# A change to a kernel

A Trainium2 kernel in raw Bass. Each change is traced through the code before it is run; then its result is given, and at the end why.

## The reference

~~~python
import numpy as np
import jax
import jax.numpy as jnp
def _softmax(x, axis=-1):
    return jax.nn.softmax(x, axis=axis)
def _gelu(x):
    return jax.nn.gelu(x, approximate=True)
def _silu(x):
    return jax.nn.silu(x)
def _sigmoid(x):
    return jax.nn.sigmoid(x)
def _layernorm(x, axis=-1, eps=1e-05):
    m = jnp.mean(x, axis=axis, keepdims=True)
    v = jnp.var(x, axis=axis, keepdims=True)
    return (x - m) / jnp.sqrt(v + eps)
def _scatter_add(tgt, idx, src, axis=0):
    return tgt.at[idx].add(src)
def _segment_sum(src, seg, n):
    return jax.ops.segment_sum(src, seg, n)
kernel_name = 'mk_macaron_d1_jaxref_r8_d07b52'
def setup_inputs(seed: int=0):
    np.random.seed(seed)
    _w = jnp.asarray
    def _L0_attn_setup():
        import jax, jax.numpy as jnp
        import numpy as np
        import math
        DIM = 128
        NUM_HEADS = 16
        BATCH = 2
        SEQ = 256
        def _get_attention_slopes(n):
            def pow2_slopes(n):
                start = 2 ** (-2 ** (-(math.log2(n) - 3)))
                return [start * start ** i for i in range(n)]
            if math.log2(n).is_integer():
                return pow2_slopes(n)
            c = 2 ** math.floor(math.log2(n))
            return pow2_slopes(c) + _get_attention_slopes(2 * c)[0::2][:n - c]
        key = jax.random.key(seed)
        k1, k2, k3 = jax.random.split(key, 3)
        x = jax.random.normal(k1, (BATCH, SEQ, DIM), dtype=jnp.float32)
        w_qkv = jax.random.normal(k2, (DIM, 3 * DIM), dtype=jnp.float32) / np.sqrt(DIM)
        w_proj = jax.random.normal(k3, (DIM, DIM), dtype=jnp.float32) / np.sqrt(DIM)
        return {'x': x, 'w_qkv': w_qkv, 'w_proj': w_proj}
    _L0_attn_in = _L0_attn_setup()
    def _L0_ffn_setup():
        import jax, jax.numpy as jnp
        import numpy as np
        D_MODEL = 128
        HIDDEN = 256
        E_ROUTED = 14
        E_SHARED = 2
        TOP_K = 2
        EPS = 1e-09
        RMS_EPS = 1.1920929e-07
        def _ffn(xn, rw, W1, W2):
            ms = jnp.mean(xn * xn, axis=-1, keepdims=True)
            h = xn * jax.lax.rsqrt(ms + RMS_EPS) * rw
            return jax.nn.silu(h @ W1) @ W2
        key = jax.random.key(seed)
        ks = jax.random.split(key, 9)
        B, T = (2, 128)
        x = jax.random.normal(ks[0], (B, T, D_MODEL), dtype=jnp.float32)
        router_w = jax.random.normal(ks[1], (D_MODEL, E_ROUTED), dtype=jnp.float32) * 0.006
        rms_w = jnp.ones((E_ROUTED, D_MODEL), dtype=jnp.float32)
        w1 = jax.random.normal(ks[2], (E_ROUTED, D_MODEL, HIDDEN), dtype=jnp.float32) * 0.02
        w2 = jax.random.normal(ks[3], (E_ROUTED, HIDDEN, D_MODEL), dtype=jnp.float32) * 0.02
        rms_w_s = jnp.ones((E_SHARED, D_MODEL), dtype=jnp.float32)
        w1_s = jax.random.normal(ks[4], (E_SHARED, D_MODEL, HIDDEN), dtype=jnp.float32) * 0.02
        w2_s = jax.random.normal(ks[5], (E_SHARED, HIDDEN, D_MODEL), dtype=jnp.float32) * 0.02
        return {'x': x, 'router_w': router_w, 'rms_w': rms_w, 'w1': w1, 'w2': w2, 'rms_w_s': rms_w_s, 'w1_s': w1_s, 'w2_s': w2_s}
    _L0_ffn_in = _L0_ffn_setup()
    _d = {'L0_attn_x': _L0_attn_in['x'], 'L0_attn_w_qkv': _L0_attn_in['w_qkv'], 'L0_attn_w_proj': _L0_attn_in['w_proj'], 'L0_ffn_router_w': _L0_ffn_in['router_w'], 'L0_ffn_rms_w': _L0_ffn_in['rms_w'], 'L0_ffn_w1': _L0_ffn_in['w1'], 'L0_ffn_w2': _L0_ffn_in['w2'], 'L0_ffn_rms_w_s': _L0_ffn_in['rms_w_s'], 'L0_ffn_w1_s': _L0_ffn_in['w1_s'], 'L0_ffn_w2_s': _L0_ffn_in['w2_s']}
    _x0 = _d['L0_attn_x']
    _d['L0_attn_x'] = jax.random.normal(jax.random.fold_in(jax.random.key(seed), 1), (4, 1024, 128), dtype=_x0.dtype)
    del _x0
    return _d
def reference(L0_attn_x, L0_attn_w_qkv, L0_attn_w_proj, L0_ffn_router_w, L0_ffn_rms_w, L0_ffn_w1, L0_ffn_w2, L0_ffn_rms_w_s, L0_ffn_w1_s, L0_ffn_w2_s):
    def _L0_attn_ref(x, w_qkv, w_proj):
        import jax, jax.numpy as jnp
        import numpy as np
        import math
        DIM = 128
        NUM_HEADS = 16
        BATCH = 2
        SEQ = 256
        def _get_attention_slopes(n):
            def pow2_slopes(n):
                start = 2 ** (-2 ** (-(math.log2(n) - 3)))
                return [start * start ** i for i in range(n)]
            if math.log2(n).is_integer():
                return pow2_slopes(n)
            c = 2 ** math.floor(math.log2(n))
            return pow2_slopes(c) + _get_attention_slopes(2 * c)[0::2][:n - c]
        B, N, D = x.shape
        H = NUM_HEADS
        Dh = D // H
        qkv = x @ w_qkv
        q, k, v = jnp.split(qkv, 3, axis=-1)
        split_heads = lambda t: t.reshape(B, N, H, Dh).transpose(0, 2, 1, 3)
        q, k, v = (split_heads(q), split_heads(k), split_heads(v))
        scale = Dh ** (-0.5)
        att = jnp.einsum('bhnd,bhmd->bhnm', q, k) * scale
        slopes = jnp.asarray(_get_attention_slopes(H), dtype=att.dtype)
        pos_bias = slopes[None, :, None, None] * jnp.arange(N, dtype=att.dtype)[None, None, None, :]
        att = att + pos_bias
        big_neg = jnp.finfo(att.dtype).min
        causal = jnp.tril(jnp.ones((N, N), dtype=bool))[None, None]
        att = jnp.where(causal, att, big_neg)
        att = jax.nn.softmax(att, axis=-1)
        out = jnp.einsum('bhnm,bhmd->bhnd', att, v)
        out = out.transpose(0, 2, 1, 3).reshape(B, N, D)
        return out @ w_proj
    def _L0_ffn_ref(x, router_w, rms_w, w1, w2, rms_w_s, w1_s, w2_s):
        import jax, jax.numpy as jnp
        import numpy as np
        D_MODEL = 128
        HIDDEN = 256
        E_ROUTED = 14
        E_SHARED = 2
        TOP_K = 2
        EPS = 1e-09
        RMS_EPS = 1.1920929e-07
        def _ffn(xn, rw, W1, W2):
            ms = jnp.mean(xn * xn, axis=-1, keepdims=True)
            h = xn * jax.lax.rsqrt(ms + RMS_EPS) * rw
            return jax.nn.silu(h @ W1) @ W2
        B, T, D = x.shape
        N = B * T
        xf = x.reshape(N, D)
        gates = jax.nn.softmax(xf @ router_w, axis=-1)
        top_v, top_i = jax.lax.top_k(gates, TOP_K)
        masked = jnp.zeros_like(gates).at[jnp.arange(N)[:, None], top_i].set(top_v)
        masked = masked / (masked.sum(axis=-1, keepdims=True) + EPS)
        routed = jax.vmap(lambda rw_, W1_, W2_: _ffn(xf, rw_, W1_, W2_))(rms_w, w1, w2)
        routed_out = jnp.einsum('end,ne->nd', routed, masked)
        shared = jax.vmap(lambda rw_, W1_, W2_: _ffn(xf, rw_, W1_, W2_))(rms_w_s, w1_s, w2_s).sum(0)
        return (routed_out + shared).reshape(B, T, D)
    x = L0_attn_x
    x = x + 0.5 * _L0_ffn_ref(_layernorm(x, axis=-1), L0_ffn_router_w, L0_ffn_rms_w, L0_ffn_w1, L0_ffn_w2, L0_ffn_rms_w_s, L0_ffn_w1_s, L0_ffn_w2_s)
    x = x + _L0_attn_ref(_layernorm(x, axis=-1), L0_attn_w_qkv, L0_attn_w_proj)
    x = x + 0.5 * _L0_ffn_ref(_layernorm(x, axis=-1), L0_ffn_router_w, L0_ffn_rms_w, L0_ffn_w1, L0_ffn_w2, L0_ffn_rms_w_s, L0_ffn_w1_s, L0_ffn_w2_s)
    return x
_drawn_inputs = setup_inputs
def setup_inputs(seed=0):
    import zlib
    import numpy as np
    out = dict(_drawn_inputs(seed))
    spreads = {'L0_ffn_rms_w': (1.0, 0.6), 'L0_ffn_rms_w_s': (1.0, 0.6)}
    factors = {}
    for name, (base, spread) in spreads.items():
        noise = np.random.default_rng([zlib.crc32(name.encode()), seed]).standard_normal(out[name].shape)
        drawn = base * np.exp(spread * noise) if base else spread * noise
        out[name] = jnp.asarray(drawn.astype(out[name].dtype))
    for name, factor in factors.items():
        out[name] = (out[name] * factor).astype(out[name].dtype)
    return out
~~~

## The kernel

This version passes the check below. Parts that the changes do not touch are left out, as marked.

~~~python
import math
from contextlib import ExitStack
import concourse.bass as bass
import numpy as np
from concourse import mybir
from concourse.alu_op_type import AluOpType as ALU
F32 = mybir.dt.float32
BF16 = mybir.dt.bfloat16
U32 = mybir.dt.uint32
I32 = mybir.dt.int32
ACT = mybir.ActivationFunctionType
AXX = mybir.AxisListType.X
P = 128
BATCH, SEQ, D = 4, 1024, 128
HEADS, DH = 16, 8
# ... lines 16 to 19 left out
TILES = BATCH * SEQ // P
BT = SEQ // P
CT = 4
# ... lines 23 to 33 left out
PAIRS = (RTILES + 1) // 2
RTILES = 2 * PAIRS
RS = 16
# ... lines 37 to 41 left out
MOVE_SEMS = 2
SCATTERS, GATHERS = (0, 1, 4, 5), (2, 3, 6, 7)
GH = 4
UNITS = HEADS // GH
PARTS = 3
# ... lines 47 to 52 stand in the diff
STEPS = [(jt, max(HALF * ih, P * jt), HALF * (ih + 1) - max(HALF * ih, P * jt), ih)
         for ih in range(2) for jt in range(4 * (ih + 1))]
NS = len(STEPS)
LAST_OF_HALF = {0: 3, 1: NS - 1}
def first_pass_banks():
    banks = []
    for it in range(BT):
        if it >= 4:
            banks += [([(h, it, 0, HALF)], 0) for h in range(GH)]
        width = P * (it % 4 + 1)
        each = {1: 4, 2: 2, 3: 1, 4: 1}[it % 4 + 1]
        for h0 in range(0, GH, each):
# ... lines 65 to 69 left out
AHEAD = 8
EARLY = sum(BANKS_IN[AHEAD:])
assert sum(BANKS_IN) == NB
def banks_at(s):
    if s < AHEAD:
        first = EARLY + sum(BANKS_IN[:s])
        return range(first, first + BANKS_IN[s]), 1
    first = sum(BANKS_IN[AHEAD:s])
    return range(first, first + BANKS_IN[s]), 2
STEP_ORDER = [
    "b s0 b s1 b u w",
    "b s0 b s1 b u w",
    "b s0 b s1 b u w",
    "b s0 b s1 b u w",
    "b s0 b s1 b u w b",
    "b s0 b s1 b u w b",
    "b s0 b s1 b u w",
    "b s0 b s1 b u w",
    "b s0 b s1 u w",
    "b s0 b s1 b u w",
    "b s0 b s1 b u w b",
    "b s0 b s1 b u w",
]
TURN = 6
FIRST_STEPS = [(0, 0, s) for s in range(TURN)]
# ... lines 95 to 100 stand in the diff
        at.append("o1")
    if s == 7:
        at.append("o0")
    if s == 8:
        at.append("max")
    if g == 0 and 2 <= s <= 5:
        at.append(("att0", "att1", "proj0", "proj1")[s - 2])
    if g == 1 and s in (3, 4, 5, 6, 9, 10, 11):
        at.append({3: "xn0", 4: "xn1", 5: "q0", 6: "q1", 9: "k0", 10: "k1", 11: "v0"}[s])
    if g == 2 and s == 0:
        at.append("v1")
    return at
NEXT_BATCHS = ("xn0", "xn1", "q0", "q1", "k0", "k1", "v0", "v1")
START = [(0, 0, 0, n) for n in (*NEXT_BATCHS, "max")]
USES = [(db, g, s, n) for db, g, s in BODY_STEPS for n in uses_at(g, s)]
LAST_BATCHS = {(1, 3): "t0", (1, 4): "t1", (1, 5): "t2", (1, 6): "t3", (1, 9): "l0", (1, 10): "l1",
               (2, 3): "t4", (2, 4): "t5", (2, 9): "rank0", (3, 8): "att0", (3, 9): "proj0"}
USES_LAST = [(db, g, s, n) for db, g, s in LAST_STEPS
             for n in (*uses_at(g, s), *([LAST_BATCHS[g, s]] if not db and (g, s) in LAST_BATCHS else []))
             if n not in NEXT_BATCHS and (g, s, n) != (UNITS - 1, 8, "max")]
END = [(1, 0, 1, "o1"), (1, 0, 3, "att1"), (1, 0, 5, "proj1")]
def numbered(uses, g, s, db=0):
    return [(i, n) for i, (d, ug, us, n) in enumerate(uses) if (d, ug, us) == (db, g, s)]
def three_in_turn():
# ... lines 125 to 129 left out
    holder[2] = ("use", len(START) - 1)
    turn = 0
    for b0, span, uses in ((0, FIRST_STEPS, []), *[(b, BODY_STEPS, USES) for b in range(BATCH - 1)],
                           (BATCH - 1, LAST_STEPS, USES_LAST)):
        last = span is LAST_STEPS
        for db, g, s in span:
            todo, ahead = banks_at(s)
            todo = [] if last and g + ahead >= UNITS else list(todo)
            apart = last and g >= 2
            for what in STEP_ORDER[s].split():
                if what == "b" and todo:
                    fills = [("bank", ((b0 + db) * UNITS + g + ahead) * NB + todo.pop(0))]
                elif what == "u":
                    fills = [("use", len(START) + b0 * len(USES) + i) for i, _ in numbered(uses, g, s, db)]
                else:
                    fills = []
                for fill in fills:
                    if apart:
                        slot[fill] = 2 if fill[0] == "use" else fill[1] % 2
                    else:
                        slot[fill] = turn
# ... lines 151 to 162 left out
STATS_PAIRS = [10, 14]
# ... lines 164 to 172 left out
FIRST_HEADS, OTHER_HEADS = range(0, GH), range(GH, HEADS)
# ... lines 174 to 191 left out
STATS_AT = [7, 8, 9, 10]
NORM_TILES = BT // len(STATS_AT)
NORMED_IN = [3, 3, 2]
ROWS_STATS_AT = [0, 4, 5, 6]
def build(nc, x, x_rows, w_qkv, w_proj, router_w, rms_w, w1, w2, rms_w_s, w1_s, w2_s, alibi, out):
    ctx = ExitStack()
    with ctx:
        def sb(name, shape, dt=F32):
            return ctx.enter_context(nc.sbuf_tensor(name, shape, dt))
        def sem(name):
            return ctx.enter_context(nc.semaphore(name))
# ... lines 203 to 211 left out
        ident = sb("ident", [P, P])
        identb = sb("identb", [P, P], BF16)
        maskb = sb("maskb", [P, P], BF16)
        experts_row = sb("experts_row", [P, E_ROUTED])
# ... lines 216 to 221 stand in the diff
        rstd = sb("rstd", [P, GT])
        ms = sb("ms", [P, GT])
        rr = sb("rr", [P, TILES])
        mva = sb("mva", [P, BT, 2])
# ... lines 226 to 252 left out
        region_a = sb("region_a", [P, 4, SEQ])
        region_b = sb("region_b", [P, 4, SEQ])
        region_c = sb("region_c", [P, 4, SEQ])
        taken = [0]
        def table(*dims, rows=P):
            at = taken[0]
            taken[0] += int(np.prod(dims))
            assert taken[0] <= 4 * SEQ
            flat = region_a[0:rows, :, :].rearrange("p a n -> p (a n)")[:, at:taken[0]]
# ... lines 262 to 272 left out
        ended = table(RTILES, E_ROUTED, rows=1)
# ... lines 274 to 295 left out
        assert taken[0] + 2 * CHUNK <= 4 * SEQ
        more_rows = more_xT.rearrange("p (t d) -> p t d", d=D)
        w12c = [region_c[:, i, :].rearrange("p (a f) -> p a f", a=2) for i in range(WEIGHTS)]
        qp_f = sb("qp", [P, PARTS * SEQ // 2])
        qp = qp_f[:, :].bitcast(BF16).rearrange("p (c n) -> p c n", n=SEQ)
        kp_f = sb("kp", [P, PARTS * SEQ // 2])
        kp = kp_f[:, :].bitcast(BF16).rearrange("p (c n) -> p c n", n=SEQ)
        vaug = sb("vaug", [P, BT, HEADS, VW])
        oT = [sb(f"oT{i}", [P, HALF]) for i in range(2)]
        xT_homes = [[kp_f[:, 0:CHUNK], kp_f[:, CHUNK:2 * CHUNK], *mid, xT2[0][:, :], xT2[1][:, :],
                     oT[0][:, :], oT[1][:, :]]
# ... lines 307 to 315 stand in the diff
        nmax1 = sb("nmax_late_keys", [P, GH, 4])
        mrest = sb("mrest", [GH * BT, P])
        mp = sb("mp", [GH * BT, PARTS, P], BF16)
        rden = sb("rden", [P, 4, GH])
        al = region_c[:, 0, :]
        al_rest = vaug[:, :, :, :].rearrange("p t h c -> p (t h c)")[:, 0:SEQ]
        ap = qp
        sorted_x = [nc.dram_tensor(f"sorted_x{i}", [RTILES * P, D], F32, kind="Internal").ap()
                    for i in range(GROUPS)]
        sorted_y = [nc.dram_tensor(f"sorted_y{i}", [RTILES * P, D], F32, kind="Internal").ap()
                    for i in range(GROUPS)]
        q_scr = nc.dram_tensor("q_scr", [5, DH, HEADS, SEQ], BF16, kind="Internal").ap()
        k_scr = nc.dram_tensor("k_scr", [PARTS, DH, HEADS, SEQ], BF16, kind="Internal").ap()
        a_scr = nc.dram_tensor("a_scr", [PARTS, HEADS, SEQ], BF16, kind="Internal").ap()
        m_scr = nc.dram_tensor("m_scr", [2, PARTS, GH, BT, P], BF16, kind="Internal").ap()
# ... lines 331 to 346 left out
        s_x = [sem(f"x_loaded{i}") for i in range(BATCH)]
# ... lines 348 to 391 left out
        s_rr = sem("a_rstd")
        s_xn = sem("a_normed")
        s_use = sem("a_shared_bank_filled")
        s_free = sem("a_shared_bank_read")
# ... lines 396 to 401 stand in the diff
        s_rows = [sem(f"a_rows_loaded{g}") for g in range(UNITS)]
        s_mp = sem("a_max_parts")
        s_mw = sem("a_max_written")
        s_mrow = sem("a_max_rows")
        s_va = sem("a_values_ready")
        s_b1 = sem("a_first_pass_bank")
# ... lines 408 to 413 stand in the diff
        s_oz = sem("a_output_bank_zeroed")
        s_out = sem("result_written")
        def use_bank(i):
            return ps_in_turn[SLOT.get(("use", i), 2)]
        block = ctx.enter_context(nc.Block())
        @block.sync
        def _(sp):
            def load_batch(b):
                sp.dma_start(xs[:, b * BT:(b + 1) * BT, :], x[:, b * BT:(b + 1) * BT, :]).then_inc(s_x[b], 16)
            sp.dma_start(al[0:HEADS, :], alibi).then_inc(s_al, 16)
            for b in range(GT // BT):
                load_batch(b)
            for dst, src in ((wr[:, :], router_w),
# ... lines 427 to 430 left out
                sp.dma_start(dst, src).then_inc(s_wsh, 16)
            for b in range(GT // BT, BATCH):
                load_batch(b)
            def fill(i):
                for at in range(0, RTILES, TILES):
                    n = min(TILES, RTILES - at)
                    sp.dma_start(sorted_x[i][at * P:(at + n) * P, :], x_rows[0:n * P, :]).then_inc(s_fill[i], 16)
            fill(0)
            for dst, src in ((w1s[:, 0:E_ROUTED, :], w1.rearrange("e d f -> d e f")),
                             *[(w2s[:, 0:E_ROUTED, c, :], w2[:, c * P:(c + 1) * P, :].rearrange(
                                 "e p d -> p e d")) for c in range(2)]):
                sp.dma_start(dst, src).then_inc(s_wrt, 16)
            fill(1)
            for dst, src in ((wqkv[:, :], w_qkv), (wproj[:, :], w_proj)):
                sp.dma_start(dst, src).then_inc(s_wat, 16)
            def constant_rows():
                sp.wait_ge(s_c, 1)
                for g in range(UNITS - 1):
                    for rows in (qs[g][TERMS:PASS1_ROWS], ks[g][PASS1_ROWS:PASS2_ROWS]):
# ... lines 450 to 455 stand in the diff
                sp.wait_ge(s_alw, 16)
                for g in range(UNITS - 1):
                    bias_rows(g)
            def bias_rows(g):
                sp.dma_start(ks[g][TERMS:PASS1_ROWS, :, :],
                             a_scr[:, g * GH:(g + 1) * GH, :]).then_inc(s_alr, 16)
            def write_queries(b, heads=range(HEADS)):
                sp.wait_ge(s_parts, 2 * b + 1)
                rows, h = slice(heads[0] * DH, (heads[-1] + 1) * DH), slice(heads[0], heads[-1] + 1)
                for c in range(5):
                    sp.dma_start(q_scr[c, :, h, :].rearrange("d h n -> h d n"), qp[rows, c % PARTS, :]
                                 ).then_inc(s_pw, 16)
            def write_keys(b, heads=range(HEADS)):
                sp.wait_ge(s_parts, 2 * b + 2)
                rows, h = slice(heads[0] * DH, (heads[-1] + 1) * DH), slice(heads[0], heads[-1] + 1)
                for c in range(PARTS):
                    sp.dma_start(k_scr[c, :, h, :].rearrange("d h n -> h d n"), kp[rows, c, :]
                                 ).then_inc(s_pw, 16)
            def write_parts(b):
                write_queries(b)
                write_keys(b)
                sp.wait_ge(s_pw, 128 * b + 256)
            def load_block(g, a, dst, src):
                rows = slice(a * PARTS * DH, (a + 1) * PARTS * DH)
                sp.dma_start(dst[rows, :, :], src[:, :, g * GH:(g + 1) * GH, :].rearrange(
                    "c d h n -> (c d) h n")).then_inc(s_rows[g], 16)
            def load_rows(g, queries=True, keys=True):
                for a in range(PARTS):
                    if queries:
                        load_block(g, a, qs[g], q_scr[a:a + PARTS])
                    if keys:
                        load_block(g, a, ks[g], k_scr)
            def max_rows(b, g):
                u = b * UNITS + g
                sp.wait_ge(s_mp, u + 1)
                sp.dma_start(m_scr[g % 2].rearrange("c h t p -> (h t) c p"), mp[:, :, :]).then_inc(s_mw, 16)
                sp.wait_ge(s_mw, 16 * u + 16)
                sp.dma_start(qs[g][PASS1_ROWS:PASS2_ROWS, :, :],
                             m_scr[g % 2].rearrange("c h t p -> c h (t p)")).then_inc(s_mrow, 16)
            def rows_of(b, g, before):
                sp.wait_ge(s_pv, 2 + (before * UNITS + g + 1) * NS)
                load_rows(g)
            def pairs(f):
                o = ffn[f]
                def load(q):
                    r, k = q // PAIRS, q % PAIRS
                    if k == 0:
                        for s, count in moved(MOVES * SCATTERS[GROUPS * f + r], MOVES):
                            sp.wait_ge(s, count)
                    if q >= 2:
                        sp.wait_ge(o.pt, q - 1)
                    rows = sorted_x[r].rearrange("(j t p) d -> j p t d", p=P, t=2)
                    sp.dma_start(xld[q % 2][:, :, :], rows[k]).then_inc(o.xl[q % 2], 16)
# ... lines 509 to 514 left out
            sp.wait_ge(s_pw, 16 * 5)
            load_rows(0, keys=False)
            sp.wait_ge(s_pw, 128)
            load_rows(0, queries=False)
            write_queries(0, OTHER_HEADS)
            write_keys(0, OTHER_HEADS)
# ... lines 521 to 532 stand in the diff
                max_rows(b, 1)
                max_rows(b, 2)
                write_parts(b + 1)
                rows_of(b + 1, 0, b)
                max_rows(b, 3)
# ... lines 538 to 541 left out
            for g in range(1, UNITS):
                max_rows(BATCH - 1, g)
            pairs(1)
            for t in range(0, TILES, BLOCK):
                sp.wait_ge(ffn[1].add, t // BLOCK + 1)
                sp.wait_ge(ffn[1].acc, t // CT + 1)
                sp.dma_start(out[:, t:t + BLOCK, :], xs[:, t:t + BLOCK, :]).then_inc(s_out, 16)
            sp.wait_ge(s_out, 16 * (TILES // BLOCK))
        @block.gpsimd
        def _(pool):
            nc.gpsimd.memset(ident[:, :], 0.0)
            pool.drain()
            nc.gpsimd.affine_select(out=ident[:, :], in_=ident[:, :], compare_op=ALU.not_equal, fill=1.0,
                                    base=0, pattern=[[-1, P]], channel_multiplier=1)
# ... lines 556 to 560 left out
            nc.gpsimd.memset(one[:, :], 1.0)
# ... lines 562 to 565 left out
            nc.gpsimd.iota(experts_row[:, :], pattern=[[1, E_ROUTED]], base=0, channel_multiplier=0,
                           allow_small_or_imprecise_dtypes=True)
            nc.gpsimd.iota(hundreds[:, :], pattern=[[P, GT]], base=0, channel_multiplier=0,
                           allow_small_or_imprecise_dtypes=True)
            nc.gpsimd.iota(tiles_row[:, :], pattern=[[1, RTILES]], base=0, channel_multiplier=0,
                           allow_small_or_imprecise_dtypes=True)
            pool.drain()
            nc.gpsimd.affine_select(out=identb[:, :], in_=identb[:, :], compare_op=ALU.not_equal, fill=1.0,
                                    base=0, pattern=[[-1, P]], channel_multiplier=1)
            nc.gpsimd.affine_select(out=tri[:, :], in_=tri[:, :], compare_op=ALU.is_gt, fill=0.0,
                                    base=0, pattern=[[1, P]], channel_multiplier=-1)
            nc.gpsimd.memset(go_on[:, :, 0:1], 0.0)
            nc.gpsimd.affine_select(out=maskb[:, :], in_=maskb[:, :], compare_op=ALU.is_ge, fill=MASKED,
                                    base=0, pattern=[[-1, P]], channel_multiplier=1)
# ... lines 580 to 601 left out
            def ffn_norms(f, batches):
                o = ffn[f]
                for b in batches:
# ... lines 605 to 610 left out
                    for c in chunks:
                        for t in range(c * CT, (c + 1) * CT):
                            nc.gpsimd.tensor_scalar(xh_tile(f, t), xs[:, t, :], mv[:, t, 0:1], rr[:, t:t + 1],
                                                    ALU.subtract, ALU.mult)
                        pool.drain().then_inc(o.xh2, 1)
            def keep_pace(f, r, move):
# ... lines 617 to 623 left out
                elif f and move < PACED:
                    pool.wait_ge(s_pv, 2 + (BATCH * UNITS - 1) * NS + SCATTER_STEP + move // 2)
# ... lines 626 to 656 left out
            def split(src, parts, tmp, n):
                nc.gpsimd.tensor_tensor(parts[:n, 0, :], src[:n, :], one[:n, :].to_broadcast([n, SEQ]), ALU.mult)
                pool.drain()
                nc.gpsimd.tensor_tensor(tmp[:n, :], src[:n, :], parts[:n, 0, :], ALU.subtract)
                pool.drain()
                nc.gpsimd.tensor_copy(parts[:n, 1, :], tmp[:n, :])
# ... lines 663 to 685 stand in the diff
            def pool_adds():
                pool.wait_ge(ffn[0].acc, CHUNKS)
                for i in range(DVE_PARTS, TOP_K * BLOCKS):
                    j, k = i // TOP_K, i % TOP_K
                    for s, count in moved(MOVES * GATHERS[1] + TOP_K * BLOCK * j, TOP_K * BLOCK):
                        pool.wait_ge(s, count)
                    for t in range(BLOCK * j, BLOCK * (j + 1)):
                        nc.gpsimd.tensor_scalar(got_rows(0, 1, k, t), got_rows(0, 1, k, t),
                                                gates[1][:, k, t:t + 1], None, ALU.mult)
                    pool.drain()
                    for t in range(BLOCK * j, BLOCK * (j + 1)):
                        rows = xs[:, GT + t, :]
                        nc.gpsimd.tensor_tensor(rows, rows, got_rows(0, 1, k, t), ALU.add)
                    pool.drain()
                pool.drain().then_inc(s_padd, 1)
            ffn_norms(0, range(BATCH))
            scatter(0, 0)
            scatter(0, 1)
# ... lines 704 to 709 stand in the diff
            pool.wait_ge(s_free, 1 + len(START) - 1)
# ... lines 711 to 722 stand in the diff
                gather(1, r)
        @block.scalar
        def _(act):
            def transposed(f, i):
                o = ffn[f]
# ... lines 728 to 732 left out
            def run_ffn(f, prologue=False):
# ... lines 734 to 740 left out
                if f:
                    silu(0)
                    use(BATCH - 1, len(START) + (BATCH - 1) * len(USES) + len(USES_LAST), 1, "att1")
# ... lines 744 to 771 left out
                def store(q):
                    act.wait_ge(o.ye, 2 + q + 1)
                    rows = sorted_y[q // PAIRS].rearrange("(j t p) d -> j p t d", p=P, t=2)
                    act.dma_start(rows[q % PAIRS], ysb[q % 2][:, :, :]).then_inc(o.ys[q % 2], 16)
# ... lines 776 to 798 left out
            def first_keys():
                act.wait_ge(s_parts, 2)
                act.wait_ge(s_pw, 16 * 5)
                rows = slice(FIRST_HEADS[0] * DH, (FIRST_HEADS[-1] + 1) * DH)
                for c in range(PARTS):
                    act.dma_start(k_scr[c, :, FIRST_HEADS[0]:FIRST_HEADS[-1] + 1, :].rearrange("d h n -> h d n"),
                                  kp[rows, c, :]).then_inc(s_pw, 16)
            def use(b, base, i, name):
# ... lines 807 to 811 left out
                act.wait_ge(s_use, base + i + 1)
                if name[:-1] == "q" and b is not None:
                    act.wait_ge(s_parts, 2 * b + 2)
                if name == "v0" and b is not None:
                    act.wait_ge(s_va, BT * b + BT)
# ... lines 817 to 829 left out
                ins.then_inc(s_free, 1)
            def output(u, ih):
                act.wait_ge(s_pv, 2 + u * NS + LAST_OF_HALF[ih] + 1)
                nc.scalar.activation(oT[ih][:, :], ps_o, ACT.Copy).then_inc(s_ot, 1)
            def steps(b0, span, uses, last=False):
                base = len(START) + b0 * len(USES)
                before = []
                for db, g, s in span:
                    b = b0 + db
                    u = b * UNITS + g
                    jt, i0, w, ih = STEPS[s]
                    for pair in range(2):
                        n = u * 2 * NS + 2 * s + pair
                        act.wait_ge(s_s, n + 1)
                        if pair == 0:
                            act.wait_ge(s_pv, u * NS + s + 1)
                        nc.scalar.activation(pT[s % 2][pair][:, :, 0:w], ps_s[pair][:, :, 0:w],
                                             ACT.Exp).then_inc(s_e, 1)
# ... lines 848 to 870 left out
        def _(dve):
# ... lines 872 to 877 left out
            dve.drain().then_inc(s_free, 1)
# ... lines 879 to 926 left out
            def add_part(f, r, i):
# ... lines 928 to 931 left out
                for t in range(BLOCK * j, BLOCK * (j + 1)):
                    rows = xs[:, r * GT + t, :]
# ... lines 934 to 937 left out
            def dispatch(f):
# ... lines 939 to 998 left out
                def place(r, part):
# ... lines 1000 to 1013 left out
                    if part == 1:
                        ins = nc.vector.tensor_tensor(flat(rank), flat(rank), before, ALU.add)
                        if (f, r) == (1, 0):
                            ins.then_inc(s_free, 1)
# ... lines 1018 to 1065 left out
            def run_ffn(f, choose, place, choose_tiles, prologue=False):
# ... lines 1067 to 1069 left out
                def add_shared(c, n):
                    dve.drain()
                    dve.wait_ge(o.used, RING + n)
                    rows = xs[:, c * CT:(c + 1) * CT, :]
                    summed = ps_o if f == 0 and n > late else ps_y[0]
                    nc.vector.scalar_tensor_tensor(rows, summed.rearrange("p (t d) -> p t d", t=CT), 0.5,
                                                   rows, ALU.mult, ALU.add).then_inc(o.acc, 1)
# ... lines 1077 to 1132 left out
                for q in range(ROUTED):
# ... lines 1134 to 1138 left out
                    if prologue and k in STATS_PAIRS:
                        at = STATS_PAIRS.index(k) * BT // len(STATS_PAIRS)
# ... lines 1141 to 1177 left out
            def reduce_bank(u, parity, n):
                pieces, half = BANKS[n]
                h0, it, _, w = pieces[0]
# ... lines 1181 to 1191 left out
            def use(b, base, i, g, name, u_next):
# ... lines 1193 to 1195 left out
                dve.wait_ge(s_use, base + i + 1)
                if name[:-1] == "l":
                    tiles = slice(BT * int(name[-1]), BT * int(name[-1]) + BT)
                    nc.vector.tensor_tensor(
# ... lines 1200 to 1202 left out
                        ).then_inc(s_free, 1)
# ... lines 1204 to 1206 left out
                elif name == "max":
# ... lines 1208 to 1212 left out
                    nc.vector.tensor_tensor(mrest[:, :], m, mp[:, 0, :], ALU.subtract).then_inc(s_free, 1)
# ... lines 1214 to 1218 left out
                elif name[0] == "o":
# ... lines 1220 to 1224 left out
                    nc.vector.tensor_tensor(
# ... lines 1226 to 1228 left out
                        ALU.mult).then_inc(s_free, 1)
                else:
                    rows = xs[:, bass.ds(b * BT + 4 * int(name[-1]), 4), :]
                    nc.vector.tensor_tensor(rows, ps_m.rearrange("p (t d) -> p t d", t=4), rows,
                                            ALU.add).then_inc(s_free, 1)
            def first_parts(kind, part):
                src, parts = (qf, qp) if kind == "q" else (kf, kp)
                if part == 0:
                    if kind == "q":
                        dve.wait_ge(s_alw, 16)
                    dve.wait_ge(s_free, [u[3] for u in START].index(kind + "1") + 2)
# ... lines 1240 to 1249 left out
            def steps(b0, span, uses, last=False):
                base = len(START) + b0 * len(USES)
                before = []
                for db, g, s in span:
# ... lines 1254 to 1267 left out
                    if g == 0 and s in STATS_AT and not last:
                        at = STATS_AT.index(s) * NORM_TILES
# ... lines 1270 to 1348 left out
        def _(pe):
# ... lines 1350 to 1368 left out
            def logits(f, c):
# ... lines 1370 to 1373 left out
                for t in range(CT):
                    at = (c * CT + t) * RS
# ... lines 1376 to 1397 left out
            def run_ffn(f, prologue=False):
# ... lines 1399 to 1470 left out
                def pair_hidden(q):
# ... lines 1472 to 1474 left out
                    for half in range(2):
                        for a in range(2):
                            at = (2 * half + a) * P
# ... lines 1478 to 1481 left out
                def pair_products(q):
                    pe.wait_ge(o.ye, q + 1)
                    pe.wait_ge(o.u, RING + shared + q + 1)
                    for a in range(2):
                        for half in range(2):
                            at = (2 * half + a) * P
                            last = mm(ps_y[q % 2][:, a * D:(a + 1) * D], uu[q % 2][:, at:at + P],
# ... lines 1489 to 1496 left out
                for q in range(ROUTED):
# ... lines 1498 to 1510 left out
                    if prologue and q - PAIRS in PROLOGUE_PAIRS:
                        i = PROLOGUE_PAIRS.index(q - PAIRS)
                        use(0, 0, i, START[i][3], 0, 0)
# ... lines 1514 to 1518 left out
                for m in range(late_units if f else HOLE_UNITS):
                    if prologue and m < PROLOGUE_LATE:
                        i = len(PROLOGUE_PAIRS) + m
                        use(0, 0, i, START[i][3], 0, 0)
# ... lines 1523 to 1525 left out
            def wait_read(held_by):
# ... lines 1527 to 1529 left out
                else:
                    pe.wait_ge(s_free, 1 + n + 1)
            def first_pass(u, b, g, n):
                pieces, half = BANKS[n]
# ... lines 1534 to 1540 stand in the diff
                for j, (h, it, j0, w) in enumerate(pieces):
                    dst = ps_in_turn[SLOT["bank", u * NB + n]][:, j * w:(j + 1) * w]
                    diagonal = j0 + w == (it + 1) * P
                    last = mm(dst, qs[g][0:PASS1_ROWS, h, it * P:(it + 1) * P],
                              ks[g][0:PASS1_ROWS, h, j0:j0 + w], start=True, stop=not diagonal)
# ... lines 1546 to 1560 stand in the diff
                jt, i0, w, ih = STEPS[s]
                if jt == 0:
                    pe.wait_ge(s_ot, 2 * u + ih + 1)
# ... lines 1564 to 1569 stand in the diff
                              start=(jt == 0), stop=(s == LAST_OF_HALF[ih]))
                last.then_inc(s_pv, 1)
            def use(b, base, i, name, u, g):
                kind, j = (name, 0) if name == "max" else (name[:-1], int(name[-1]))
                cols = slice(512 * j, 512 * (j + 1))
# ... lines 1575 to 1580 left out
                ps_m = use_bank(base + i)
                pe.wait_ge(s_free, base + i + 1)
                held_by = HELD_BY.get(("use", base + i))
# ... lines 1584 to 1590 left out
                elif kind in ("q", "k"):
                    at = 0 if kind == "q" else D
                    last = mm(ps_m, wqkv[:, at:at + D], xnT[:, cols], start=True, stop=True)
# ... lines 1594 to 1610 left out
                elif kind == "max":
                    last = nc.tensor.transpose(ps_m[0:GH * BT, 0:P],
# ... lines 1613 to 1618 left out
            def steps(b0, span, uses, last=False):
                base = len(START) + b0 * len(USES)
                for db, g, s in span:
                    b = b0 + db
                    u = b * UNITS + g
                    s1, g1 = (s + 1, g) if s + 1 < NS else (0, (g + 1) % UNITS)
                    u1 = u if s + 1 < NS else u + 1
                    more = not (last and g == UNITS - 1 and s == NS - 1)
                    todo, ahead = banks_at(s)
                    if last and g + ahead >= UNITS:
                        todo = []
                    gb, bb = (g + ahead) % UNITS, b + (g + ahead) // UNITS
                    todo = list(todo)
                    for what in STEP_ORDER[s].split():
                        if what == "b" and todo:
                            first_pass(u + ahead, bb, gb, todo.pop(0))
# ... lines 1635 to 1641 stand in the diff
                            for i, name in numbered(uses, g, s, db):
                                if name == "max":
                                    use(0, base, i, name, u + 1, g + 1)
                                elif name in ("o0", "o1"):
                                    use(0, base, i, name, u if name == "o0" else u - 1, 0)
                                else:
                                    use(b + 1, base, i, name, 0, 0)
                    if last:
                        if (g, s) in EARLY_LOGITS:
                            pe.wait_ge(s_red, 2 + BATCH * UNITS * NB)
# ... lines 1652 to 1654 left out
            pe.wait_ge(s_alr, 16 * (UNITS - 1))
            pe.wait_ge(s_ones, ONES_ROWS)
            pe.wait_ge(ffn[0].ye, 2 + ROUTED)
            for n in range(NB):
                first_pass(0, 0, 0, n)
                if n in UNIT_BANKS:
                    late_product(HOLE_UNITS + UNIT_BANKS.index(n))
                if n + HIDDEN_AHEAD in UNIT_BANKS:
                    late_hidden(HOLE_UNITS + UNIT_BANKS.index(n + HIDDEN_AHEAD) + 2)
            use(0, 0, len(START) - 1, "max", 0, 0)
            for n in range(EARLY):
                first_pass(1, 0, 1, n)
# ... lines 1667 to 1674 stand in the diff
            steps(BATCH - 1, LAST_STEPS, USES_LAST, True)
            pe.wait_ge(s_e, 2 + 2 * BATCH * UNITS * NS)
            run_ffn(1)
def kernel(L0_attn_x, L0_attn_w_qkv, L0_attn_w_proj, L0_ffn_router_w, L0_ffn_rms_w, L0_ffn_w1,
           L0_ffn_w2, L0_ffn_rms_w_s, L0_ffn_w1_s, L0_ffn_w2_s):
# ... lines 1680 to 1682 left out
    start = 2.0 ** (-2.0 ** (-(math.log2(HEADS) - 3)))
    slopes = np.array([start * start ** i for i in range(HEADS)], np.float32)
    alibi = slopes[:, None] * np.arange(SEQ, dtype=np.float32)[None, :]
# ... lines 1686 to 1694 left out
    out = nc.dram_tensor("out", (BATCH, SEQ, D), F32, kind="ExternalOutput").ap()
# ... lines 1696 to 1700 left out
~~~

## The check

Each version is built for the chip and then run in the instruction-level simulator with its race detector on. The run must end, and the outputs must be finite and agree with the reference within bounds. A version can fail by a data race, a semaphore race, a deadlock, NaN or inf, wrong values, a read of memory that it has not written, or a refusal by the build. The simulator fills memory that was never written with NaN and refuses most reads of bytes that still belong to an earlier tile. The race detector takes semaphore waits and drains, with what follows from them, as order. Queue order serves between TensorE's matmuls and transposes, except in the row-tile case below; on another engine it does not order a compute instruction's write after an earlier compute instruction's read, whatever the distance. It also counts as data races, when nothing orders them, two engines on one PSUM bank and 32-partition quadrant, reads included; two matmuls from different row tiles of one tiling mode into one bank and quadrant; and two Pool instructions in which different Q7 cores both read or both write the same 16 partitions, the cores being counted from each operand's start partition. A wait on an engine's compute instruction covers its earlier compute instructions. Most reads of SBUF or PSUM bytes last written under another tensor's name are refused, padding included.

## Change 1, to the kernel above

~~~diff
--- before.py
+++ after.py
@@ -47,6 +47,7 @@
 TERMS = PARTS * PARTS * DH
 PASS1_ROWS = TERMS + PARTS
 PASS2_ROWS = PASS1_ROWS + PARTS
+ALL_ROWS = PASS2_ROWS + BT
 HALF = 512
 VW = DH + 1
 MASKED = -1e30
@@ -95,6 +96,11 @@
 BODY_STEPS = ([(0, 0, s) for s in range(TURN, NS)] + [(0, g, s) for g in range(1, UNITS) for s in range(NS)]
               + [(1, 0, s) for s in range(TURN)])
 LAST_STEPS = BODY_STEPS[:-TURN]
+SELECTS = [(b, g, s) for b in range(BATCH) for g in range(UNITS) for s, (jt, i0, _, _) in enumerate(STEPS)
+           if i0 == jt * P and ((b, g) in ((0, 3), (1, 0), (1, 3), (2, 0), (2, 3), (3, 1), (3, 2))
+                                or (b, g) in ((0, 2), (1, 2), (2, 2)) and s >= AHEAD)]
+def selected(b, g, s):
+    return 2 * (SELECTS.index((b, g, s)) + 1)
 def uses_at(g, s):
     at = []
     if s == 1:
@@ -216,6 +222,7 @@
         minus_half = sb("minus_half", [P, GT])
         ln_eps = sb("ln_eps", [P, GT])
         one = sb("one", [P, 1])
+        corners = sb("corners", [BT, 2, BT, P], BF16)
         stats = sb("stats", [P, GT, 6])
         mv = sb("mv", [P, TILES, 2])
         var_eps = sb("var_eps", [P, GT])
@@ -307,9 +314,9 @@
                     for mid in ((more_xT[:, 0:CHUNK], more_xT[:, CHUNK:2 * CHUNK]),
                                 (qp_f[:, 0:CHUNK], qp_f[:, CHUNK:2 * CHUNK]))]
         late_rows = region_c[:, :, :].rearrange("p a n -> p (a n)").bitcast(BF16).rearrange(
-            "p (a h n) -> p a h n", a=2, h=GH)[0:PASS2_ROWS]
-        qs = [sb(f"qs{g}", [PASS2_ROWS, GH, SEQ], BF16) for g in range(UNITS - 1)] + [late_rows[:, 0]]
-        ks = [sb(f"ks{g}", [PASS2_ROWS, GH, SEQ], BF16) for g in range(UNITS - 1)] + [late_rows[:, 1]]
+            "p (a h n) -> p a h n", a=2, h=GH)[0:ALL_ROWS]
+        qs = [sb(f"qs{g}", [ALL_ROWS, GH, SEQ], BF16) for g in range(UNITS - 1)] + [late_rows[:, 0]]
+        ks = [sb(f"ks{g}", [ALL_ROWS, GH, SEQ], BF16) for g in range(UNITS - 1)] + [late_rows[:, 1]]
         ONES_ROWS = 16 * 2 * (UNITS - 1)
         pT = [[work[:, 4 * i + 2 * j:4 * i + 2 * j + 2, :] for j in range(2)] for i in range(2)]
         nmax = [sb(f"nmax{i}", [P, GH, BT]) for i in range(2)]
@@ -396,6 +403,8 @@
         s_parts = sem("a_parts_made")
         s_alp = sem("a_bias_parts_made")
         s_ones = sem("a_ones_loaded")
+        s_cor = sem("a_corners_made")
+        s_corl = sem("a_corners_loaded")
         s_alw = sem("a_bias_written")
         s_alr = sem("a_bias_rows")
         s_pw = sem("a_parts_written")
@@ -408,6 +417,7 @@
         s_red = sem("a_first_pass_reduced")
         s_s = sem("a_scores")
         s_e = sem("a_probs")
+        s_sel = sem("a_probs_selected")
         s_pv = sem("a_outputs")
         s_ot = sem("a_output_in_sbuf")
         s_max = sem("a_maxima")
@@ -450,6 +460,12 @@
                         sp.dma_start(rows.rearrange("p h (c n) -> p (h c) n", n=P),
                                      onesb[0:PARTS, :].unsqueeze(1).to_broadcast([PARTS, GH * BT, P])
                                      ).then_inc(s_ones, 16)
+            def corner_rows():
+                sp.wait_ge(s_cor, 1)
+                for g in range(UNITS - 1):
+                    for i, rows in enumerate((qs[g][PASS2_ROWS:ALL_ROWS], ks[g][PASS2_ROWS:ALL_ROWS])):
+                        sp.dma_start(rows, corners[:, i, :, :].rearrange("p c n -> p (c n)").unsqueeze(
+                            1).to_broadcast([BT, GH, SEQ])).then_inc(s_corl, 16)
             def write_bias():
                 sp.wait_ge(s_alp, 1)
                 sp.dma_start(a_scr.rearrange("c h n -> h c n"), ap[0:HEADS, :, :]).then_inc(s_alw, 16)
@@ -521,12 +537,17 @@
             sp.wait_ge(s_pw, 256)
             for g in range(1, UNITS - 1):
                 load_rows(g)
+            corner_rows()
             max_rows(0, 0)
             sp.wait_ge(ffn[0].add, BLOCKS + DVE_PARTS // TOP_K)
             sp.wait_ge(s_padd, 1)
             sp.wait_ge(s_ones, ONES_ROWS)
             for rows in (qs[UNITS - 1][TERMS:PASS1_ROWS], ks[UNITS - 1][PASS1_ROWS:PASS2_ROWS]):
                 sp.dma_start(rows, ks[0][PASS1_ROWS:PASS2_ROWS, :, :]).then_inc(s_alr, 16)
+            sp.wait_ge(s_corl, 16 * 2 * (UNITS - 1))
+            for rows in (qs, ks):
+                sp.dma_start(rows[UNITS - 1][PASS2_ROWS:ALL_ROWS], rows[0][PASS2_ROWS:ALL_ROWS, :, :]
+                             ).then_inc(s_alr, 16)
             bias_rows(UNITS - 1)
             load_rows(UNITS - 1)
             with sp.Fori(0, BATCH - 1) as b:
@@ -663,23 +684,33 @@
                 pool.drain()
                 nc.gpsimd.tensor_tensor(parts[:n, 2, :], tmp[:n, :], parts[:n, 1, :], ALU.subtract)
             def values(b):
+                for jt in range(BT):
+                    value(b, jt)
+            def value(b, jt):
                 v = vst[:, :, :].rearrange("p t (h d) -> p t h d", d=DH)
-                for jt in range(BT):
-                    if not isinstance(b, int):
-                        pool.wait_ge(s_pv, 2 + b * UNITS * NS - (BT - 1 - jt))
-                    nc.gpsimd.tensor_tensor(vaug[:, jt, :, 0:DH], v[:, jt, :, :],
-                                            one[:, :].unsqueeze(2).to_broadcast([P, HEADS, DH]),
-                                            ALU.mult).then_inc(s_va, 1)
+                if b:
+                    pool.wait_ge(s_pv, 2 + b * UNITS * NS - (BT - 1 - jt))
+                nc.gpsimd.tensor_tensor(vaug[:, jt, :, 0:DH], v[:, jt, :, :],
+                                        one[:, :].unsqueeze(2).to_broadcast([P, HEADS, DH]),
+                                        ALU.mult).then_inc(s_va, 1)
+            def select(b, g, s):
+                for pair in range(2):
+                    pool.wait_ge(s_e, 2 + (b * UNITS + g) * 2 * NS + 2 * s + pair + 1)
+                    probs = pT[s % 2][pair][:, :, 0:P]
+                    nc.gpsimd.affine_select(out=probs, in_=probs, compare_op=ALU.is_ge, fill=0.0, base=0,
+                                            pattern=[[0, 2], [1, P]], channel_multiplier=-1).then_inc(s_sel, 1)
             def norm(b):
                 pool.wait_ge(s_mv, b + 1)
                 powers(0, BT, False)
                 pool.drain().then_inc(s_rr, 1)
-            def make_parts(b, base, names):
+            def make_queries(b, base, names):
                 at = {n: i for i, (_, _, _, n) in enumerate(names)}
                 pool.wait_ge(s_free, base + at["q1"] + 2)
                 pool.wait_ge(s_pw, 128 * b + 128)
                 split(qf, qp, rest, P)
                 pool.drain().then_inc(s_parts, 1)
+            def make_keys(b, base, names):
+                at = {n: i for i, (_, _, _, n) in enumerate(names)}
                 pool.wait_ge(s_free, base + at["k1"] + 2)
                 split(kf, kp, rest, P)
                 pool.drain().then_inc(s_parts, 1)
@@ -704,6 +735,15 @@
             pool.wait_ge(s_alp, 1)
             nc.gpsimd.memset(vaug[:, :, :, DH:VW], 1.0)
             pool.drain()
+            nc.gpsimd.memset(corners[:, :, :, :], 0.0)
+            pool.drain()
+            nc.gpsimd.memset(corners[:, 0, :, 0:P // 2], 1.0)
+            nc.gpsimd.memset(corners[:, 1, :, P // 2:P], MASKED)
+            pool.drain()
+            for i in range(2):
+                nc.gpsimd.affine_select(out=corners[:, i, :, :], in_=corners[:, i, :, :], compare_op=ALU.is_equal,
+                                        fill=0.0, base=0, pattern=[[-1, BT], [0, P]], channel_multiplier=1)
+            pool.drain().then_inc(s_cor, 1)
             gather(0, 0, 0, GATHER_FIRST)
             norm(0)
             gather(0, 0, GATHER_FIRST)
@@ -711,12 +751,29 @@
             values(0)
             gather(0, 1)
             pool_adds()
-            with pool.Fori(0, BATCH - 1) as b:
-                norm(b + 1)
-                make_parts(b + 1, len(START) + b * len(USES), USES)
-                pool.wait_ge(s_free, 2 + len(START) + b * len(USES) + [u[3] for u in USES].index("v1"))
-                values(b + 1)
+            for b in range(BATCH - 1):
+                base = len(START) + b * len(USES)
+                for g in range(UNITS):
+                    for s in range(NS):
+                        if (b, g, s) in SELECTS:
+                            select(b, g, s)
+                        if b and (g, s) == (0, 0):
+                            value(b, BT - 1)
+                        if (g, s) == (1, 0):
+                            norm(b + 1)
+                        if (g, s) == (1, 7):
+                            make_queries(b + 1, base, USES)
+                        if (g, s) == (1, NS - 1):
+                            make_keys(b + 1, base, USES)
+                        if (g, s) == (2, NS - 1):
+                            pool.wait_ge(s_free, 2 + base + [u[3] for u in USES].index("v1"))
+                        if g == UNITS - 1 and s >= NS - BT + 1:
+                            value(b + 1, s - (NS - BT + 1))
+            value(BATCH - 1, BT - 1)
             ffn_norms(1, range(BATCH - 1))
+            for b, g, s in SELECTS:
+                if b == BATCH - 1:
+                    select(b, g, s)
             for r in range(GROUPS):
                 scatter(1, r)
             for r in range(GROUPS):
@@ -1534,7 +1591,7 @@
                 if n == 0:
                     pe.wait_ge(s_rows[g], 16 * 2 * PARTS * (b + 1))
                     if g == UNITS - 1:
-                        pe.wait_ge(s_alr, 16 * (UNITS + 2))
+                        pe.wait_ge(s_alr, 16 * (UNITS + 4))
                 held_by = HELD_BY["bank", u * NB + n]
                 if held_by:
                     wait_read(held_by)
@@ -1546,15 +1603,15 @@
                     if diagonal:
                         last = mm(dst[:, w - P:w], identb[:, :], maskb[:, :], start=False, stop=True)
                 last.then_inc(s_b1, 1)
-            def scores(u, g, s, pair):
+            def scores(u, b, g, s, pair):
                 jt, i0, w, ih = STEPS[s]
+                masked = i0 == jt * P and (b, g, s) not in SELECTS
                 pe.wait_ge(s_e, u * 2 * NS + 2 * s + pair + 1)
                 for j in range(2):
                     h = 2 * pair + j
-                    diagonal = i0 == jt * P
                     last = mm(ps_s[pair][:, j, 0:w], ks[g][:, h, jt * P:(jt + 1) * P],
-                              qs[g][:, h, i0:i0 + w], start=True, stop=not diagonal)
-                    if diagonal:
+                              qs[g][:, h, i0:i0 + w], start=True, stop=not masked)
+                    if masked:
                         last = mm(ps_s[pair][:, j, 0:P], maskb[:, :], identb[:, :], start=False, stop=True)
                 last.then_inc(s_s, 1)
             def weigh(u, b, g, s):
@@ -1564,6 +1621,8 @@
                 if g == 0 and s <= LAST_OF_HALF[0] or g == 0 and jt > LAST_OF_HALF[0]:
                     pe.wait_ge(s_va, BT * b + jt + 1)
                 pe.wait_ge(s_e, 2 + u * 2 * NS + 2 * s + 2)
+                if (b, g, s) in SELECTS:
+                    pe.wait_ge(s_sel, selected(b, g, s))
                 for h in range(GH):
                     last = mm(ps_o[32 * h:32 * h + VW, i0 - HALF * ih:HALF],
                               vaug[:, jt, g * GH + h, :], pT[s % 2][h // 2][:, h % 2, 0:w],
@@ -1635,7 +1694,7 @@
                         elif what in ("s0", "s1") and more:
                             if what == "s0" and s1 == 0:
                                 pe.wait_ge(s_mrow, 16 * (u1 + 1))
-                            scores(u1, g1, s1, int(what[1]))
+                            scores(u1, u1 // UNITS, g1, s1, int(what[1]))
                         elif what == "w":
                             weigh(u, b, g, s)
                         elif what == "u":
@@ -1667,8 +1726,9 @@
             pe.wait_ge(s_mrow, 16)
             pe.wait_ge(s_oz, 1)
             pe.wait_ge(ffn[0].u, RING + NH * CHUNKS + ROUTED)
-            scores(0, 0, 0, 0)
-            scores(0, 0, 0, 1)
+            pe.wait_ge(s_corl, 16 * 2 * (UNITS - 1))
+            scores(0, 0, 0, 0, 0)
+            scores(0, 0, 0, 0, 1)
             steps(0, FIRST_STEPS, [])
             for b in range(BATCH - 1):
                 steps(b, BODY_STEPS, USES)
~~~

### Trace

1. Hunks in order.
   - `ALL_ROWS` = 78 + 8 = 86.
   - `SELECTS` and `selected` list unit steps and give counts on `s_sel`.
   - `corners` is a new SBUF tensor, [8, 2, 8, 128] bf16.
   - `qs`, `ks` and `late_rows` grow from 78 to 86 partitions.
   - New semaphores are `s_cor`, `s_corl` and `s_sel`.
   - SP gains `corner_rows`, a wait on `s_corl`, and two DMAs on `s_alr`.
   - Pool gets `value`, `select`, `make_queries` and `make_keys`, builds `corners`, and its `Fori` becomes a Python loop.
   - PE changes: `s_alr` count UNITS + 4, a `b` argument and `masked` in `scores`, an `s_sel` wait in `weigh`, and an `s_corl` wait before the first scores.

2. Row content. The zero memset is drained. The memsets then put 1.0 in `corners[:, 0, :, 0:64]` and MASKED in `corners[:, 1, :, 64:128]`. After another drain, `affine_select` with value p - c keeps only p == c. Both halves start at partition 0, so the same Q7 core serves them, and the two slices are disjoint. The matmul term is sum over c of q_c(i) * k_c(j). That is -1e30 only when i and j share a 128-block, i is in its first half and j in its second half. All those pairs have j > i, so no causal score changes. Where the `maskb` product is also kept, the sum is -2e30, finite in fp32.

3. Can the unmasked future scores overflow `Exp`? Within one 64-half the key leads by at most 63, and the largest slope is 2^-0.5, so the bias lead is 44.5. Score differences of normalised rows are of order ten, below the roughly 88 where fp32 exp overflows. Without the corner term the lead would be 127 * 0.707 = 90, so the corner rows are what bounds it. The select then writes 0.0.

4. Select geometry. Scores have keys on partitions and queries on the free axis. `pattern=[[0, 2], [1, P]], channel_multiplier=-1` gives i - j, kept for >= 0. Diagonal steps have i0 = 128 jt: s = 0, 1, 2, 3 and 8, 9, 10, 11. Their widths are 512, 384, 256, 128 twice, so `0:P` is always the diagonal block. `SELECTS` for g = 2 in batches 0 to 2 takes s = 8 to 11 only.

5. Row loads. `corner_rows` issues 2 * 3 = 6 DMAs, hence `s_corl` = 96, the count both waiters use. They write partitions 78 to 85, while first-pass matmuls read 0 to 74. PE waits for 96 before `scores(0, 0, 0, 0, 0)`. For unit 3 the copies are issued after SP's own wait for 96. `s_alr` receives 3 bias + 2 ones + 2 corner + 1 bias = 8 increments of 16 = 128 = 16 * (4 + 4). Can the later ones meet PE's wait for 48? SP first passes `max_rows(0, 0)`, whose `s_mp` needs first-pass work that PE issues after that wait, so no.

6. Late rows lie in `region_c`, which held FFN weights on all partitions. The new DMAs follow `sp.wait_ge(ffn[0].add, ...)` and `s_padd`, as do the neighbouring rows' DMAs, and they use that tensor's name.

7. `pT` hazards, unit u, step s, n = 24u + 2s + pair. `select` waits for `s_e` >= 2 + n + 1, exactly exp n. `weigh` waits for both exps and then for `selected`. ACT's next write to `pT[s % 2]`, at s + 2, waits for `s_pv` >= 12u + s + 3, which is weigh s. Weigh s waited for the select. The chain orders Pool's read and write before ACT's overwrite, and also orders Pool's next visit to that buffer.

8. Counts on `s_sel`. List order is (0,2,8..11), (0,3,all), (1,0,all), (1,2,8..11), (1,3,all), (2,0,all), (2,2,8..11), (2,3,all), (3,1,all), (3,2,all). The Pool loops visit b, g, s in that order, with two increments each. First: `selected(0,2,8)` = 2. Index 4, (0,3,0), gives 10. No position is visited twice, since the final loop takes b == 3 only. PE's `u1 // UNITS` gives the right batch across the turn: u1 = 4 gives b = 1, g1 = 0.

9. Pool order in batch b: could a select wait behind work that needs a later weigh? `make_queries` at (1,7) needs q1, from step (1,6). `make_keys` at (1,11) needs k1, from (1,10). Unit 3's `max_rows` on SP sits behind `write_parts(b + 1)`, which needs `make_keys`; PE needs that `s_mrow` at (2,11). Pool does `make_keys` before any (2,8) select, so that loop is open. The v1 wait at (2,11) concerns step (2,0).

10. Values. At (3,s), s = 5..11, Pool runs `value(b + 1, s - 5)`. For jt = 0, b = 0 its wait is 2 + 48 - 7 = 43 = 2 + 36 + 5, so weighs 0 to 4 of unit 3; weigh 4 is the last reader of jt 0. For jt = 6 it is 49, weighs to 10; select 10 was issued before. `value(1, 7)` comes after select(1,0,0) and waits for 50, all of batch 0. Select(1,0,0) needs exp 0 of unit 4, which needs only weigh 10 of unit 3. PE then needs `s_va` 9 for jt 0 (already given) and 16 at s = 11. For batch 3, `value(BATCH - 1, BT - 1)` waits for 146. ACT's v0 wait for 8b + 8 is met by then.

11. `norm(b + 1)` moves to (1,0), behind select (1,0,11) in batch 1. That select needs exp 11 of unit 4, whose scores PE issues in step (0,10). Next-batch statistics run at g = 0, s = 7 to 10, and xn0 is used at (1,3). The printed order has room and shows no cycle; DVE's exact wait is left out.

12. Last batch. `ffn_norms(1, range(BATCH - 1))` precedes select(3,1,0). It needs statistics of batch 2, whose `proj1` falls at (3,0,5). If DVE publishes them at g = 1, s = 4 to 6 (`ROWS_STATS_AT`), then weigh(3,1,0) waits for the select, the select waits for the norms, and DVE waits for banks of stalled PE steps: a deadlock. If they are published in unit 0's remaining steps, nothing blocks. The lines using `ROWS_STATS_AT` and the waits of `ffn_norms` are left out, so this stays the open risk, without a printed line that proves it.

13. Space: `corners` adds 4096 bytes per partition; the row growth adds none. The total cannot be formed. Pool touches only SBUF, with fp32 or bf16 operands.

14. Weighing: every printed count and data chain agrees. The riskiest new access is Pool's in-place write of `pT`, closed by `pe.wait_ge(s_sel, selected(b, g, s))` followed by ACT's `s_pv` wait. The remaining danger is the last-batch queue order of step 12. The forecast is a pass, with deadlock as the main alternative.

Verdict before the run: it passes the check (chance of passing: 70 in 100).

### Result

The version passed the check.

## Why change 1 passed

A near version produced NaN or inf:

~~~text
NonfiniteError: dt.float32@banks_set:[[4096, 128], [1, 1024]]_acted has 3 nonfinite elements, 0.002288818359375%
~~~

From that version to this one (the hunks that bear on the fault; 3 others are left out):

~~~diff
--- before.py
+++ after.py
@@ -313,7 +315,7 @@
                                 (qp_f[:, 0:CHUNK], qp_f[:, CHUNK:2 * CHUNK]))]
         late_rows = region_c[:, :, :].rearrange("p a n -> p (a n)").bitcast(BF16).rearrange(
-            "p (a h n) -> p a h n", a=2, h=GH)[0:PASS2_ROWS]
-        qs = [sb(f"qs{g}", [PASS2_ROWS, GH, SEQ], BF16) for g in range(UNITS - 1)] + [late_rows[:, 0]]
-        ks = [sb(f"ks{g}", [PASS2_ROWS, GH, SEQ], BF16) for g in range(UNITS - 1)] + [late_rows[:, 1]]
+            "p (a h n) -> p a h n", a=2, h=GH)[0:ALL_ROWS]
+        qs = [sb(f"qs{g}", [ALL_ROWS, GH, SEQ], BF16) for g in range(UNITS - 1)] + [late_rows[:, 0]]
+        ks = [sb(f"ks{g}", [ALL_ROWS, GH, SEQ], BF16) for g in range(UNITS - 1)] + [late_rows[:, 1]]
         ONES_ROWS = 16 * 2 * (UNITS - 1)
         pT = [[work[:, 4 * i + 2 * j:4 * i + 2 * j + 2, :] for j in range(2)] for i in range(2)]
@@ -457,4 +461,10 @@
                                      onesb[0:PARTS, :].unsqueeze(1).to_broadcast([PARTS, GH * BT, P])
                                      ).then_inc(s_ones, 16)
+            def corner_rows():
+                sp.wait_ge(s_cor, 1)
+                for g in range(UNITS - 1):
+                    for i, rows in enumerate((qs[g][PASS2_ROWS:ALL_ROWS], ks[g][PASS2_ROWS:ALL_ROWS])):
+                        sp.dma_start(rows, corners[:, i, :, :].rearrange("p c n -> p (c n)").unsqueeze(
+                            1).to_broadcast([BT, GH, SEQ])).then_inc(s_corl, 16)
             def write_bias():
                 sp.wait_ge(s_alp, 1)
@@ -528,4 +538,5 @@
             for g in range(1, UNITS - 1):
                 load_rows(g)
+            corner_rows()
             max_rows(0, 0)
             sp.wait_ge(ffn[0].add, BLOCKS + DVE_PARTS // TOP_K)
@@ -534,4 +545,8 @@
             for rows in (qs[UNITS - 1][TERMS:PASS1_ROWS], ks[UNITS - 1][PASS1_ROWS:PASS2_ROWS]):
                 sp.dma_start(rows, ks[0][PASS1_ROWS:PASS2_ROWS, :, :]).then_inc(s_alr, 16)
+            sp.wait_ge(s_corl, 16 * 2 * (UNITS - 1))
+            for rows in (qs, ks):
+                sp.dma_start(rows[UNITS - 1][PASS2_ROWS:ALL_ROWS], rows[0][PASS2_ROWS:ALL_ROWS, :, :]
+                             ).then_inc(s_alr, 16)
             bias_rows(UNITS - 1)
             load_rows(UNITS - 1)
@@ -721,4 +736,13 @@
             nc.gpsimd.memset(vaug[:, :, :, DH:VW], 1.0)
             pool.drain()
+            nc.gpsimd.memset(corners[:, :, :, :], 0.0)
+            pool.drain()
+            nc.gpsimd.memset(corners[:, 0, :, 0:P // 2], 1.0)
+            nc.gpsimd.memset(corners[:, 1, :, P // 2:P], MASKED)
+            pool.drain()
+            for i in range(2):
+                nc.gpsimd.affine_select(out=corners[:, i, :, :], in_=corners[:, i, :, :], compare_op=ALU.is_equal,
+                                        fill=0.0, base=0, pattern=[[-1, BT], [0, P]], channel_multiplier=1)
+            pool.drain().then_inc(s_cor, 1)
             gather(0, 0, 0, GATHER_FIRST)
             norm(0)
@@ -1568,5 +1592,5 @@
                     pe.wait_ge(s_rows[g], 16 * 2 * PARTS * (b + 1))
                     if g == UNITS - 1:
-                        pe.wait_ge(s_alr, 16 * (UNITS + 2))
+                        pe.wait_ge(s_alr, 16 * (UNITS + 4))
                 held_by = HELD_BY["bank", u * NB + n]
                 if held_by:
@@ -1703,4 +1727,5 @@
             pe.wait_ge(s_oz, 1)
             pe.wait_ge(ffn[0].u, RING + NH * CHUNKS + ROUTED)
+            pe.wait_ge(s_corl, 16 * 2 * (UNITS - 1))
             scores(0, 0, 0, 0, 0)
             scores(0, 0, 0, 0, 1)
~~~

The easiest place to break was the exp of future scores in a diagonal block. `scores` now skips the `maskb` product for steps in `SELECTS`, so ACT takes `Exp` of them before Pool's `affine_select` writes 0.0.

The code gives a largest slope of 2^-0.5. A key 127 places ahead thus leads by 127 * 0.707 = 89.8 in bias alone, past fp32 exp's limit of about 88.7. The near version lacks only the corner rows. Its message names an `_acted` result with 3 nonfinite elements. Three of 128 * 1024 is 0.0022888 %, and 1024 elements per partition fits two heads of a 512-wide step. Likely this is a selected diagonal step with jt 0 or 4; the message does not name it.

Here `nc.gpsimd.memset(corners[:, 1, :, P // 2:P], MASKED)`, paired with ones in the first query half, adds -1e30 exactly where the query is in a block's first half and the key in its second. The remaining future lead is at most 63 * 0.707 = 44.5. The rows are in place before use through `pe.wait_ge(s_corl, 16 * 2 * (UNITS - 1))` and, for the last unit, `pe.wait_ge(s_alr, 16 * (UNITS + 4))`. The select would overwrite those infinities with 0.0, so the message alone does not show that the final output would be wrong; no run on a chip is shown.

The trace in hindsight. The forecast was right. Step 3 decided it: it computed the 90 lead without corners and the 44.5 with them, which is what the near version's run bears out. Steps 2 and 5 supplied the row content and the counts 96 and 128, both of which recount.

Step 14 named the in-place write of `pT` as the riskiest access, whereas the near run points at the overflow. Step 3's "of order ten" for score differences was an estimate. Steps 11 and 12 rested on left-out lines about statistics and `ffn_norms`; the pass settles that no deadlock arises there in the simulator, and that the space total of step 13 fits.

To carry over. When a mask added before `Exp` is replaced by a select after it, bound the largest unmasked score, bias lead included, against fp32 exp's range, since the check also looks at the intermediate result.
